# A change to a kernel

A Trainium2 kernel in raw Bass. Each change is traced through the code before it is run; then its result is given, and at the end why.

## The inputs

From the reference program:

~~~python
kernel_name = 'mk_metaformer_d1_conv_nhwc128_r4_08b6ea'
~~~

The reference program's inputs, by name, type and shape:

~~~text
x: float32 [1, 128, 128, 32]
L0_conv_Z_mask_row: float32 [1, 128, 128]
L0_conv_ln1_w: float32 [32]
L0_conv_ln1_b: float32 [32]
L0_conv_lrp_w: float32 [64, 32]
L0_conv_lrp_b: float32 [64]
L0_conv_gate_w: float32 [64, 32]
L0_conv_gate_b: float32 [64]
L0_conv_og_w: float32 [32, 32]
L0_conv_og_b: float32 [32]
L0_conv_ln2_w: float32 [32]
L0_conv_ln2_b: float32 [32]
L0_conv_op_w: float32 [32, 32]
L0_conv_out_bias: float32 [32]
L0_ffn_router_w: float32 [32, 8]
L0_ffn_router_b: float32 [8]
L0_ffn_expert_w: float32 [8, 32, 32]
L0_ffn_expert_b: float32 [8, 32]
~~~

## The kernel

This version passes the check below. Parts that the changes do not touch are left out, as marked.

~~~python
from contextlib import ExitStack
import concourse.bass as bass
from concourse import mybir
P = 128
N = 128
C = 32
E = 8
R = P // C
F1 = 4 * C
G = 8
JG = N // G
W = JG * C
CH = JG // R
PARTS = 3
KW = R * PARTS * E
LN_C_EPS = 1e-6
LN_EPS = 1e-5
ALU = mybir.AluOpType
ACT = mybir.ActivationFunctionType
F32 = mybir.dt.float32
BF16 = mybir.dt.bfloat16
AX_X = mybir.AxisListType.X
EARLY = [("w1", R * F1), ("b1", R * F1), ("ln1_w", 1), ("ln1_b", 1), ("centre", P), ("mean", P), ("ident", P),
         ("mask", N)]
LATE = [("w4", R * 2 * C), ("router", R * E), ("expert", 2 * C), ("expert_b", 2 * C), ("ln2_w", 1), ("ln2_b", 1),
        ("og_b", R * C), ("out_b", C), ("router_b", E), ("part", PARTS), ("sel", 2 * R * P), ("prio", E)]
def columns(parts):
    at, out = 0, {}
    for name, width in parts:
        out[name] = (at, width)
        at += width
    return out, at
def bass_metaformer(nc, x_k, x_i, early, late, out):
    ecol, EW = columns(EARLY)
    lcol, LW = columns(LATE)
    with ExitStack() as ctx:
        def sb(name, width, dt=F32):
            return ctx.enter_context(nc.sbuf_tensor(name, [P, width], dt))
        def sem(name):
            return ctx.enter_context(nc.semaphore(name))
        def grid(ap, inner=C):
            return ap.rearrange("p (j c) -> p j c", c=inner)
        ps = ctx.enter_context(nc.psum_tensor("ps", [P, 8, 512], F32))
        xk = sb("xk", N * C)
# ... lines 45 to 49 left out
        x1F = lr[:, 0:N * C]
        x1c = lr[:, N * C:2 * N * C]
        early_sb = sb("early_sb", EW)
# ... lines 53 to 55 left out
        gates = sb("gates", 4 * W)
        sq = sb("sq", 2 * W)
        stats = sb("stats", 4 * N)
        nmean, ssum, std, rstd = (stats[:, n * N:(n + 1) * N] for n in range(4))
        ones_b = sb("ones_b", P, BF16)
        ones_f = sb("ones_f", P)
        lnb = sb("lnb", P)
        w1in = sb("w1in", R * F1)
        wexp = sb("wexp", 2 * C)
        w1 = sb("w1m", R * F1)
# ... lines 66 to 74 left out
        logit = sb("logit", N * E)
        tk = [sb(f"tk{n}", N * E) for n in range(3)]
        pair = sb("pair", 4 * N)
        w3 = sb("w3", N * PARTS * E, BF16)
        w3F = sb("w3F", N * N // R, BF16)
        xrep = sb("xrep", R * W)
        def ecp(name):
            a, w = ecol[name]
            return early_sb[:, a:a + w]
        def lcp(name):
            a, w = lcol[name]
            return late_sb[:, a:a + w]
# ... lines 87 to 89 left out
        s_early = sem("early_loaded")
# ... lines 91 to 93 left out
        s_ones = sem("ones_ready")
        s_dve = sem("dve_step")
        s_mean = sem("mean_ready")
        s_sum = sem("sum_ready")
        s_cent = sem("centred")
        s_sq = sem("squares_ready")
        s_var = sem("variance_ready")
        s_std = sem("std_ready")
        s_lnb = sem("shift_ready")
# ... lines 103 to 122 left out
        s_gs = sem("out_gate_ready")
        s_u1 = sem("update_scaled")
# ... lines 125 to 128 left out
        s_f5 = sem("x1F_ready")
        s_c5 = sem("x1_centred")
        s_q5 = sem("x1_squares_ready")
        s_l5 = sem("logits_ready")
        s_v5 = sem("x1_sums_ready")
        s_norm = sem("logits_scaled")
        s_logit = sem("router_logits_ready")
        s_cand = sem("candidates_marked")
        s_rank = sem("candidates_ranked")
        s_rem = sem("remainder_ready")
        s_part = sem("part_ready")
        s_wt = sem("weights_transposed")
        s_wf = sem("w3F_ready")
        s_xh = sem("xhat_ready")
# ... lines 143 to 149 left out
        s_o = sem("result_T_ready")
        s_out = [sem(f"out_stored{n}") for n in range(2)]
        s_rstd = sem("rstd_ready")
        s_diff = sem("logit_difference_ready")
        s_prob = sem("probabilities_ready")
        block = ctx.enter_context(nc.Block())
        SPREAD = [2, 3, 6, 7]
        def prod(slot, n):
            return (tri, triF)[slot][:, n * W:(n + 1) * W]
        def xhat4(slot):
            return xi[:, slot * R * W:(slot + 1) * R * W]
        def w3part(n, part):
            return w3[:, :].rearrange("p (h j n e) -> p h j n e", h=2, n=PARTS, e=E)[:, n, :, part, :]
        yF = sq
        ident_b = sb("ident_b", P, BF16)
        def wait(eng, semaphore, value):
            if not isinstance(value, int) or value > 0:
                eng.wait_ge(semaphore, value)
        def groups(eng, body):
            body(0, 0)
            body(1, 1)
            with eng.Fori(1, G // 2) as turn:
                body(turn * 2, 0)
                body(turn * 2 + 1, 1)
        def ahead(eng, first, then):
            first(0, 0)
            first(1, 1)
            then(0, 0)
            first(2, 0)
            then(1, 1)
            with eng.Fori(1, G // 2 - 1) as turn:
                first(turn * 2 + 1, 1)
                then(turn * 2, 0)
                first(turn * 2 + 2, 0)
                then(turn * 2 + 1, 1)
            first(G - 1, 1)
            then(G - 2, 0)
            then(G - 1, 1)
        def far_ahead(eng, first, then):
            first(0, 0)
            first(1, 1)
            for g in range(2):
                first(g + 2, g)
                then(g, g)
            with eng.Fori(1, G // 2 - 1) as turn:
                for n in range(2):
                    first(turn * 2 + (n + 2), n)
                    then(turn * 2 + n, n)
            then(G - 2, 0)
            then(G - 1, 1)
# ... lines 200 to 214 left out
            after(G - 2, 0)
            before(G - 1, 1)
            after(G - 1, 1)
        def half(slot, p):
            b = 4 * slot + 2 * p
            return ps[:, b:b + 2, :].rearrange("p b (r f) -> p (b r) f", f=F1)
        @block.sync
        def _(sp):
            sp.dma_start(early_sb[:, :], early).then_inc(s_early, 16)
            QW = N * C // 4
            for n in range(4):
                sp.dma_start(xk[:, n * QW:(n + 1) * QW], x_k[:, n * QW:(n + 1) * QW]).then_inc(s_xk[n], 16)
            sp.dma_start(late_sb[:, :], late).then_inc(s_late, 16)
            sp.dma_start(xi[:, :], x_i).then_inc(s_xi, 16)
            def store(g, slot):
                sp.wait_ge(s_o, g + 1)
                sp.dma_start(out[:, bass.ds(g * W, W)], ering[:, slot * W:(slot + 1) * W])\
                    .then_inc(s_out[slot], 16)
            groups(sp, store)
            for stored in s_out:
                sp.wait_ge(stored, 16 * G // 2)
        @block.gpsimd
        def _(pool):
            pool.memset(ones_b[:, :], 1.0).then_inc(s_ones, 1)
            pool.memset(ones_f[:, :], 1.0).then_inc(s_ones, 1)
            QJ = N // 4
            for n in range(4):
                pool.wait_ge(s_mean, n + 1)
                v = grid(xk[:, n * QJ * C:(n + 1) * QJ * C])
                m = nmean[:, n * QJ:(n + 1) * QJ].unsqueeze(2).broadcast_to([P, QJ, C])
                pool.tensor_tensor(v, v, m, ALU.add).then_inc(s_cent, 1)
            def masked(g, slot):
                for p in range(2):
                    pool.wait_ge(s_gate, 2 * g + (p + 1))
                    v = grid(gates[:, (2 * slot + p) * W:(2 * slot + p + 1) * W], 2 * C)
                    m = mask[:, bass.ds(g * JG + 8 * p, 8)].unsqueeze(2).broadcast_to([P, 8, 2 * C])
                    pool.tensor_tensor(v, v, m, ALU.mult).then_inc(s_gm, 1)
            groups(pool, masked)
            pool.wait_ge(s_xi, 16)
            pool.wait_ge(s_trs, 4)
            pool.wait_ge(s_trd, 4)
            def residual(g, slot):
                pool.tensor_tensor(xi[:, bass.ds(g * W, W)], xi[:, bass.ds(g * W, W)],
                                   tri[:, bass.ds(g * W, W)], ALU.add).then_inc(s_res, 1)
            groups(pool, residual)
            HE = N * E // 2
            def shifted(g, slot):
                pool.wait_ge(s_u1, g + 1)
                v = grid(sq[:, slot * W:(slot + 1) * W])
                pool.tensor_tensor(v, v, cb[:, :].unsqueeze(1).broadcast_to([P, JG, C]), ALU.add)\
                    .then_inc(s_u2, 1)
            groups(pool, shifted)
            pool.wait_ge(s_rstd, 1)
            pool.wait_ge(s_l5, 2 * G)
            for n in range(2):
                v = grid(logit[:, n * HE:(n + 1) * HE], E)
                pool.tensor_tensor(v, v, rstd[:, n * N // 2:(n + 1) * N // 2].unsqueeze(2)
                                   .broadcast_to([P, N // 2, E]), ALU.mult).then_inc(s_norm, 1)
            for n in range(2):
                v = grid(logit[:, n * HE:(n + 1) * HE], E)
                pool.wait_ge(s_norm, n + 1)
                pool.tensor_tensor(v, v, lcp("router_b").unsqueeze(1).broadcast_to([P, N // 2, E]),
                                   ALU.add).then_inc(s_logit, 1)
            for at in (0, 2):
                for n in range(2):
                    v = grid(tk[at][:, n * HE:(n + 1) * HE], E)
                    pool.wait_ge(s_cand, at + n + 1)
                    pool.tensor_tensor(v, v, lcp("prio").unsqueeze(1).broadcast_to([P, N // 2, E]),
                                       ALU.mult).then_inc(s_rank, 1)
            def xhat(g, slot):
                wait(pool, s_rep, 4 * g - 4)
                pool.tensor_tensor(xhat4(slot).rearrange("p (j e c) -> p j e c", e=R, c=C),
                                   grid(x1c)[:, bass.ds(g * JG, JG), :].unsqueeze(2).broadcast_to([P, JG, R, C]),
                                   rstd[:, bass.ds(g * JG, JG)].unsqueeze(2).unsqueeze(3).broadcast_to([P, JG, R, C]),
                                   ALU.mult).then_inc(s_xh, 1)
            groups(pool, xhat)
        @block.scalar
        def _(act):
            def square_quarter(n):
                act.wait_ge(s_cent, n + 1)
                act.activation(gates_q(n), xk[:, n * 1024:(n + 1) * 1024], ACT.Square).then_inc(s_sq, 1)
            def gates_q(n):
                return gates[:, (n % 2) * 1024:(n % 2 + 1) * 1024]
            for n in range(4):
                if n >= 2:
                    act.wait_ge(s_sum, n - 1)
                square_quarter(n)
            act.wait_ge(s_var, 1)
            act.activation(std, ssum, ACT.Sqrt).then_inc(s_std, 1)
            def evacuate(g, slot):
                act.wait_ge(s_tp, g + 1)
                act.activation(fring[:, slot * W:(slot + 1) * W], ps[:, 4 * slot, :], ACT.Copy, bias=1.0).then_inc(s_xT, 1)
            def gate(p):
                def body(g, slot):
                    act.wait_ge(s_proj, 2 * g + (p + 1))
                    act.activation(grid(gates[:, (2 * slot + p) * W:(2 * slot + p + 1) * W], 2 * C),
                                   half(slot, p)[:, :, 0:2 * C], ACT.Sigmoid).then_inc(s_gate, 1)
                return body
# ... lines 313 to 317 left out
            def triF_copy(g, slot):
                act.wait_ge(s_t4, g + 1)
                act.activation(triF[:, bass.ds(g * W, W)], ps[:, slot, :], ACT.Copy).then_inc(s_f4, 1)
            def square4(g, slot):
                act.wait_ge(s_c4, g + 1)
                wait(act, s_v4, g - 1)
                act.activation(gates[:, slot * W:(slot + 1) * W], ps[:, 2 + slot, :], ACT.Square).then_inc(s_q4, 1)
            ahead(act, triF_copy, square4)
            act.wait_ge(s_var, 2)
            act.activation(std, ssum, ACT.Sqrt).then_inc(s_std, 1)
            def out_gate(g, slot):
                act.wait_ge(s_go, g + 1)
                wait(act, s_u3, g - 1)
                act.activation(grid(gates[:, slot * W:(slot + 1) * W]),
                               grid(ps[:, 4 + 2 * slot, :]),
                               ACT.Sigmoid).then_inc(s_gs, 1)
            groups(act, out_gate)
            def x1F_copy(g, slot):
                act.wait_ge(s_t5, g + 1)
                act.activation(x1F[:, bass.ds(g * W, W)], ps[:, slot, :], ACT.Copy).then_inc(s_f5, 1)
            def rc(slot):
                return ps[:, 2 + 2 * slot:4 + 2 * slot, 0:2 * R * (C + E)].rearrange("p b (j f) -> p b j f", f=C + E)
            def square5(g, slot):
                act.wait_ge(s_c5, g + 1)
                act.activation(x1c[:, bass.ds(g * W, W)].rearrange("p (b j c) -> p b j c", b=2, c=C),
                               rc(slot)[:, :, :, 0:C], ACT.Copy).then_inc(s_l5, 1)
                act.activation(logit[:, bass.ds(g * JG * E, JG * E)].rearrange("p (b j c) -> p b j c", b=2, c=E),
                               rc(slot)[:, :, :, C:C + E], ACT.Copy).then_inc(s_l5, 1)
                wait(act, s_v5, g - 1)
                act.activation(gates[:, (2 + slot) * W:(3 + slot) * W].rearrange("p (b j c) -> p b j c", b=2, c=C),
                               rc(slot)[:, :, :, 0:C], ACT.Square).then_inc(s_q5, 1)
            ahead(act, x1F_copy, square5)
            act.wait_ge(s_var, 3)
            act.activation(std, ssum, ACT.Sqrt).then_inc(s_std, 1)
            for n in range(2):
                lo, hi = n * N // 2, (n + 1) * N // 2
                act.wait_ge(s_diff, n + 1)
                act.activation(pair[:, 2 * N + lo:2 * N + hi], pair[:, N + lo:N + hi], ACT.Sigmoid,
                               scale=-1.0).then_inc(s_prob, 1)
                act.activation(pair[:, 3 * N + lo:3 * N + hi], pair[:, N + lo:N + hi], ACT.Sigmoid).then_inc(s_prob, 1)
            for part in range(PARTS):
                for n in range(2):
                    act.wait_ge(s_rem, 2 * part + n + 1)
                    act.activation(w3part(n, part), grid(tk[0][:, n * N * E // 2:(n + 1) * N * E // 2], E),
                                   ACT.Copy).then_inc(s_part, 1)
            def w3F_copy(g, slot):
                act.wait_ge(s_wt, g + 1)
                act.activation(w3F[0:KW, bass.ds(g * W, W)], ps[0:KW, slot, 0:W // 2].bitcast(BF16),
                               ACT.Copy).then_inc(s_wf, 1)
            groups(act, w3F_copy)
            def replicate(g, slot):
                for r in range(R):
                    act.wait_ge(s_rep, 4 * g + (r + 1))
                    wait(act, s_pr, 8 * g + (2 * r - 6))
                    act.activation(xrep[:, r * W:(r + 1) * W], ps[:, r % 2, :], ACT.Copy, bias=1.0).then_inc(s_xr, 1)
            def result(g, slot, stored):
                act.wait_ge(s_bk, g + 1)
                wait(act, s_out[slot], 16 * stored)
                act.activation(ering[:, slot * W:(slot + 1) * W], ps[:, 4 + slot, :], ACT.Copy).then_inc(s_o, 1)
# ... lines 377 to 389 left out
        def _(pe):
# ... lines 391 to 419 left out
            def turn_tri(g):
                for q in range(CH):
                    t = pe.transpose(ps[:, g % 2, q * P:(q + 1) * P], tri[:, g * W + q * P:g * W + (q + 1) * P], ident)
                t.then_inc(s_t4, 1)
# ... lines 424 to 446 left out
            def gate_update(g):
                if g >= 2:
                    pe.wait_ge(s_gs, g - 1)
                    pe.wait_ge(s_u1, g - 1)
                for q in range(CH):
                    chunk = triF[:, g * W + q * P:g * W + (q + 1) * P]
                    cols = slice(q * P, (q + 1) * P)
                    pe.matmul(ps[:, 4 + 2 * (g % 2), cols], chunk, w4[:, 0:P], start=True, stop=False)
                    pe.matmul(ps[:, 4 + 2 * (g % 2), cols], ones_b[:, :], bias4[:, :], start=False, stop=True)
                    m = pe.matmul(ps[:, 5 + 2 * (g % 2), cols], chunk, w4[:, P:2 * P], start=True, stop=True)
                m.then_inc(s_go, 1)
            for g in range(G):
                gate_update(g)
            def turn_x1(g):
                pe.wait_ge(s_x1, g + 1)
                for q in range(CH):
                    t = pe.transpose(ps[:, g % 2, q * P:(q + 1) * P], x1[:, g * W + q * P:g * W + (q + 1) * P], ident)
                t.then_inc(s_t5, 1)
            def centre_x1(g):
                pe.wait_ge(s_f5, g + 1)
                if g >= 2:
                    pe.wait_ge(s_q5, g - 1)
                elif g == 0:
                    pe.wait_ge(s_u1, G)
                    pe.wait_ge(s_gs, G)
                    pe.wait_ge(s_q4, G)
                for q in range(CH):
                    m = pe.matmul(ps[:, 2 + 2 * (g % 2) + q // 2, (q % 2) * R * (C + E):(q % 2 + 1) * R * (C + E)],
                                  x1F[:, g * W + q * P:g * W + (q + 1) * P], rcm[:, :], start=True, stop=True)
                m.then_inc(s_c5, 1)
            turn_x1(0)
            for g in range(G):
                if g + 1 < G:
                    if g >= 1:
                        pe.wait_ge(s_f5, g)
                    turn_x1(g + 1)
                centre_x1(g)
            pe.wait_ge(s_part, 2 * PARTS)
            for g in range(G):
                if g >= 2:
                    pe.wait_ge(s_wf, g - 1)
                for q in range(CH):
                    n = g * CH + q
# ... lines 490 to 545 left out
        def _(dve):
            steps = [0]
            def link(ins):
                steps[0] += 1
                ins.then_inc(s_dve, 1)
                dve.wait_ge(s_dve, steps[0])
            def over(small, n, inner):
                return small.unsqueeze(2).broadcast_to([P, n, inner])
# ... lines 554 to 562 left out
                link(dve.tensor_copy(part, value))
                link(dve.scalar_tensor_tensor(out=to, in0=part, scalar=sel[:, 2:3], in1=other,
                                              op0=ALU.mult, op1=ALU.add))
            dve.wait_ge(s_early, 16)
            dve.wait_ge(s_ones, 2)
            link(dve.tensor_scalar(w1in[:, :], ecp("w1"), ecp("ln1_w"), None, ALU.mult))
            dve.tensor_scalar(lnb[:, :], ecp("mean"), ecp("ln1_b"), None, ALU.mult).then_inc(s_lnb, 1)
            QJ = N // 4
            for n in range(4):
                dve.wait_ge(s_xk[n], 16)
                link(dve.tensor_reduce(ssum[:, n * QJ:(n + 1) * QJ], grid(xk[:, n * QJ * C:(n + 1) * QJ * C]),
                                       AX_X, ALU.add))
                dve.tensor_scalar(nmean[:, n * QJ:(n + 1) * QJ], ssum[:, n * QJ:(n + 1) * QJ], -1.0 / C, None,
                                  ALU.mult).then_inc(s_mean, 1)
            dve.wait_ge(s_brow, 1)
            dve.scalar_tensor_tensor(out=w1[:, :], in0=ecp("b1"), scalar=1.0 / C, in1=ps[:, 7, :],
                                     op0=ALU.mult, op1=ALU.add).then_inc(s_w1, 1)
            for n in range(4):
                dve.wait_ge(s_sq, n + 1)
                link(dve.tensor_reduce(ssum[:, n * QJ:(n + 1) * QJ],
                                       grid(gates[:, (n % 2) * 1024:(n % 2 + 1) * 1024]), AX_X, ALU.add))
                dve.engine_nop().then_inc(s_sum, 1)
            def normaliser(scale, shift, turn):
                dve.tensor_scalar(ssum, ssum, scale, shift, ALU.mult, ALU.add).then_inc(s_var, 1)
                dve.wait_ge(s_std, turn)
                link(dve.reciprocal(rstd, std))
            normaliser((1.0 + LN_EPS) / C, LN_C_EPS * LN_EPS, 1)
            def scaled(g, slot):
                wait(dve, s_tp, g - 1)
                dve.tensor_tensor(grid(ering[:, slot * W:(slot + 1) * W]), grid(xk[:, :])[:, bass.ds(g * JG, JG), :],
                                  over(rstd[:, bass.ds(g * JG, JG)], JG, C), ALU.mult).then_inc(s_xs, 1)
            def gated(g, slot):
                for p in range(2):
                    dve.wait_ge(s_gm, 2 * g + (p + 1))
                    dve.tensor_tensor(lr[:, :].rearrange("p (f i) -> p i f", i=N)[:, bass.ds(g * JG + 8 * p, 8), :],
                                      half(slot, p)[:, :, 2 * C:4 * C],
                                      grid(gates[:, (2 * slot + p) * W:(2 * slot + p + 1) * W], 2 * C),
                                      ALU.mult).then_inc(s_lr, 1)
            far_ahead(dve, scaled, gated)
            dve.wait_ge(s_late, 16)
            dve.tensor_scalar(w4in[:, :], lcp("w4"), lcp("ln2_w"), None, ALU.mult)
            link(dve.tensor_scalar(lnb[:, :], ones_f[:, :], lcp("ln2_b"), None, ALU.mult))
            dve.engine_nop().then_inc(s_lnb, 1)
            link(dve.tensor_copy(split_a[:, 0:R * C], lcp("og_b")))
            split_selected(split_a[:, 0:R * C], split_b[:, 0:R * C], part_b[:, 0:R * C], bias4[:, :])
# ... lines 608 to 613 left out
            def sums(squares, done, at):
                def body(g, slot):
                    dve.wait_ge(squares, g + 1)
                    dve.tensor_reduce(ssum[:, bass.ds(g * JG, JG)], grid(gates[:, (at + slot) * W:(at + slot + 1) * W]),
                                      AX_X, ALU.add).then_inc(done, 1)
                return body
            groups(dve, sums(s_q4, s_v4, 0))
            dve.wait_ge(s_v4, G)
            dve.tensor_scalar(ssum, ssum, 1.0 / C, LN_EPS, ALU.mult, ALU.add).then_inc(s_var, 1)
            dve.wait_ge(s_brow, 5)
            link(dve.scalar_tensor_tensor(out=wexp[:, :], in0=lcp("expert_b"), scalar=1.0 / C, in1=ps[:, 7, 0:2 * C],
                                          op0=ALU.mult, op1=ALU.add))
# ... lines 626 to 628 left out
            link(dve.tensor_copy(w4[:, P:2 * P], ps[:, 5, P:2 * P]))
            link(dve.tensor_copy(rv[:, :, 0:C], centre.rearrange("p (r c) -> p r c", c=C)))
            dve.tensor_copy(rv[:, :, C:C + E], ps[:, 6, 0:R * E].rearrange("p (r e) -> p r e", e=E)).then_inc(s_w4, 1)
            dve.wait_ge(s_std, 2)
            link(dve.reciprocal(rstd, std))
            def update(g, slot):
                dve.wait_ge(s_go, g + 1)
                wait(dve, s_x1, g - 1)
                dve.tensor_tensor(grid(sq[:, slot * W:(slot + 1) * W]),
                                  grid(ps[:, 5 + 2 * slot, :]),
                                  over(rstd[:, bass.ds(g * JG, JG)], JG, C), ALU.mult).then_inc(s_u1, 1)
            def close(g, slot):
                dve.wait_ge(s_u2, g + 1)
                dve.wait_ge(s_gs, g + 1)
                v = sq[:, slot * W:(slot + 1) * W]
                dve.tensor_tensor(v, v, gates[:, slot * W:(slot + 1) * W], ALU.mult).then_inc(s_u3, 1)
                dve.wait_ge(s_res, g + 1)
                dve.wait_ge(s_u3, g + 1)
                dve.tensor_tensor(x1[:, bass.ds(g * W, W)], v, xi[:, bass.ds(g * W, W)], ALU.add).then_inc(s_x1, 1)
            ahead(dve, update, close)
            groups(dve, sums(s_q5, s_v5, 2))
            dve.wait_ge(s_v5, G)
            normaliser(1.0 / C, LN_EPS, 3)
            dve.engine_nop().then_inc(s_rstd, 1)
            HN = N // 2
            def of(tile, n, inner=E):
                return tile[:, n * HN * inner:(n + 1) * HN * inner]
            def each(tile, n):
                return grid(of(tile, n), E)
            best, gap, p1, p2 = (pair[:, n * N:(n + 1) * N] for n in range(4))
            top = ssum
            first, rest, second = tk
            def candidates(values, largest, to, n):
                link(dve.tensor_reduce(of(largest, n, 1), each(values, n), AX_X, ALU.max))
                dve.tensor_tensor(each(to, n), each(values, n), over(of(largest, n, 1), HN, E),
                                  ALU.is_equal).then_inc(s_cand, 1)
            def pick(to, n, count):
                dve.wait_ge(s_rank, count)
                link(dve.tensor_reduce(of(top, n, 1), each(to, n), AX_X, ALU.max))
                link(dve.tensor_tensor(each(to, n), each(to, n), over(of(top, n, 1), HN, E), ALU.is_equal))
            for n in range(2):
                dve.wait_ge(s_logit, n + 1)
                candidates(logit, best, first, n)
            for n in range(2):
                pick(first, n, n + 1)
                link(dve.scalar_tensor_tensor(out=of(rest, n), in0=of(first, n), scalar=-1e30, in1=of(logit, n),
                                              op0=ALU.mult, op1=ALU.add))
                candidates(rest, gap, second, n)
            for n in range(2):
                dve.wait_ge(s_cand, 3 + n)
                dve.tensor_tensor(of(gap, n, 1), of(gap, n, 1), of(best, n, 1), ALU.subtract).then_inc(s_diff, 1)
            for n in range(2):
                pick(second, n, n + 3)
            for n in range(2):
                dve.wait_ge(s_prob, 2 * n + 2)
                link(dve.tensor_tensor(each(first, n), each(first, n), over(of(p1, n, 1), HN, E), ALU.mult))
                link(dve.tensor_tensor(each(second, n), each(second, n), over(of(p2, n, 1), HN, E), ALU.mult))
                dve.tensor_tensor(of(first, n), of(first, n), of(second, n), ALU.add).then_inc(s_rem, 1)
            for part in range(PARTS - 1):
                for n in range(2):
                    dve.wait_ge(s_part, 2 * part + n + 1)
                    dve.tensor_tensor(each(first, n), each(first, n), w3part(n, part), ALU.subtract).then_inc(s_rem, 1)
            def products(g, slot):
                wait(dve, s_y, g - 1)
                for r in range(R):
                    dve.wait_ge(s_xr, 4 * g + (r + 1))
                    for h in range(2):
                        n = 2 * r + h
                        dve.wait_ge(s_wb, 8 * g + (n + 1))
                        dve.tensor_tensor(prod(slot, n), ps[:, SPREAD[n % 4], :], xrep[:, r * W:(r + 1) * W],
                                          ALU.mult).then_inc(s_pr, 1)
            def add_x1(g, slot):
                dve.wait_ge(s_y, g + 1)
                wait(dve, s_bk, g - 1)
                dve.tensor_tensor(yF[:, slot * W:(slot + 1) * W], ps[:, 4 + slot, :],
                                  x1F[:, bass.ds(g * W, W)], ALU.add).then_inc(s_yf, 1)
            ahead(dve, products, add_x1)
_OUT = ((1, N, N, C), "float32")
def kernel(**inputs):
# ... lines 708 to 713 left out
    def blocks(m):
        out = _np.zeros((R, m.shape[0], R, m.shape[1]), f32)
        for r in range(R):
            out[r, :, r, :] = m
        return out.reshape(R * m.shape[0], R * m.shape[1])
    def rows(v, times=1):
        return _np.tile(v, times)[None, :].repeat(P, axis=0)
    def column(v):
        return _np.tile(v, R)[:, None]
    ident = _np.eye(P, dtype=f32)
    centre = blocks(_np.eye(C, dtype=f32) - _np.full((C, C), 1.0 / C, f32))
    part = _np.eye(P, PARTS, dtype=f32)
# ... lines 726 to 730 left out
    prio = rows(_np.arange(E, 0, -1).astype(f32))
    fields = {
        "w1": blocks(_np.concatenate([a["gate_w"].T, a["lrp_w"].T], axis=1)),
        "b1": blocks(_np.tile(_np.concatenate([a["gate_b"], a["lrp_b"]]), (C, 1))),
# ... lines 735 to 753 left out
    args = [nc.dram_tensor(n, v.shape, _mybir.dt.from_np(v.dtype), kind="ExternalInput").ap()
            for n, v in arrays.items()]
    out = nc.dram_tensor("out_0", (N, N * C), _mybir.dt.from_np(_np.dtype(_OUT[1])), kind="ExternalOutput").ap()
# ... lines 757 to 760 left out
~~~

## The check

Each version is built for the chip and then run in the instruction-level simulator with its race detector on. The run must end, and the outputs must be finite and agree with the reference within bounds. A version can fail by a data race, a semaphore race, a deadlock, NaN or inf, wrong values, a read of memory that it has not written, or a refusal by the build. The simulator fills memory that was never written with NaN and refuses most reads of bytes that still belong to an earlier tile.

## Change 1, to the kernel above

~~~diff
--- before.py
+++ after.py
@@ -95,7 +95,7 @@
         s_dve = sem("dve_step")
         s_mean = sem("mean_ready")
         s_sum = sem("sum_ready")
-        s_cent = sem("centred")
+        s_cent = [sem(f"centred{n}") for n in range(4)]
         s_sq = sem("squares_ready")
         s_var = sem("variance_ready")
         s_std = sem("std_ready")
@@ -131,12 +131,13 @@
         s_q5 = sem("x1_squares_ready")
         s_l5 = sem("logits_ready")
         s_v5 = sem("x1_sums_ready")
-        s_norm = sem("logits_scaled")
-        s_logit = sem("router_logits_ready")
-        s_cand = sem("candidates_marked")
-        s_rank = sem("candidates_ranked")
-        s_rem = sem("remainder_ready")
-        s_part = sem("part_ready")
+        s_cand, s_rank, s_diff, s_prob, s_rem, s_part = (
+            [sem(f"{name}{n}") for n in range(2)] for name in
+            ("candidates_marked", "candidates_ranked", "logit_difference_ready", "probabilities_ready",
+             "remainder_ready", "part_ready"))
+        s_rstd1 = sem("mixer_rstd_ready")
+        s_var5 = sem("x1_variance_ready")
+        s_std5 = sem("x1_std_ready")
         s_wt = sem("weights_transposed")
         s_wf = sem("w3F_ready")
         s_xh = sem("xhat_ready")
@@ -150,8 +151,6 @@
         s_o = sem("result_T_ready")
         s_out = [sem(f"out_stored{n}") for n in range(2)]
         s_rstd = sem("rstd_ready")
-        s_diff = sem("logit_difference_ready")
-        s_prob = sem("probabilities_ready")
         block = ctx.enter_context(nc.Block())
         SPREAD = [2, 3, 6, 7]
         def prod(slot, n):
@@ -186,8 +185,6 @@
             then(G - 2, 0)
             then(G - 1, 1)
         def far_ahead(eng, first, then):
-            first(0, 0)
-            first(1, 1)
             for g in range(2):
                 first(g + 2, g)
                 then(g, g)
@@ -215,15 +212,23 @@
             after(G - 2, 0)
             before(G - 1, 1)
             after(G - 1, 1)
+        QJ = N // 4
+        HN = N // 2
+        X1_LAG = 2
+        def centre_quarter(eng, n):
+            v = grid(xk[:, n * QJ * C:(n + 1) * QJ * C])
+            m = nmean[:, n * QJ:(n + 1) * QJ].unsqueeze(2).broadcast_to([P, QJ, C])
+            return eng.tensor_tensor(v, v, m, ALU.add)
         def half(slot, p):
             b = 4 * slot + 2 * p
             return ps[:, b:b + 2, :].rearrange("p b (r f) -> p (b r) f", f=F1)
         @block.sync
         def _(sp):
-            sp.dma_start(early_sb[:, :], early).then_inc(s_early, 16)
             QW = N * C // 4
             for n in range(4):
                 sp.dma_start(xk[:, n * QW:(n + 1) * QW], x_k[:, n * QW:(n + 1) * QW]).then_inc(s_xk[n], 16)
+                if n == 1:
+                    sp.dma_start(early_sb[:, :], early).then_inc(s_early, 16)
             sp.dma_start(late_sb[:, :], late).then_inc(s_late, 16)
             sp.dma_start(xi[:, :], x_i).then_inc(s_xi, 16)
             def store(g, slot):
@@ -237,12 +242,9 @@
         def _(pool):
             pool.memset(ones_b[:, :], 1.0).then_inc(s_ones, 1)
             pool.memset(ones_f[:, :], 1.0).then_inc(s_ones, 1)
-            QJ = N // 4
-            for n in range(4):
-                pool.wait_ge(s_mean, n + 1)
-                v = grid(xk[:, n * QJ * C:(n + 1) * QJ * C])
-                m = nmean[:, n * QJ:(n + 1) * QJ].unsqueeze(2).broadcast_to([P, QJ, C])
-                pool.tensor_tensor(v, v, m, ALU.add).then_inc(s_cent, 1)
+            for n in (1, 2):
+                pool.wait_ge(s_mean, n)
+                centre_quarter(pool, n).then_inc(s_cent[n], 1)
             def masked(g, slot):
                 for p in range(2):
                     pool.wait_ge(s_gate, 2 * g + (p + 1))
@@ -257,30 +259,19 @@
                 pool.tensor_tensor(xi[:, bass.ds(g * W, W)], xi[:, bass.ds(g * W, W)],
                                    tri[:, bass.ds(g * W, W)], ALU.add).then_inc(s_res, 1)
             groups(pool, residual)
-            HE = N * E // 2
             def shifted(g, slot):
                 pool.wait_ge(s_u1, g + 1)
                 v = grid(sq[:, slot * W:(slot + 1) * W])
                 pool.tensor_tensor(v, v, cb[:, :].unsqueeze(1).broadcast_to([P, JG, C]), ALU.add)\
                     .then_inc(s_u2, 1)
             groups(pool, shifted)
-            pool.wait_ge(s_rstd, 1)
-            pool.wait_ge(s_l5, 2 * G)
             for n in range(2):
-                v = grid(logit[:, n * HE:(n + 1) * HE], E)
-                pool.tensor_tensor(v, v, rstd[:, n * N // 2:(n + 1) * N // 2].unsqueeze(2)
-                                   .broadcast_to([P, N // 2, E]), ALU.mult).then_inc(s_norm, 1)
-            for n in range(2):
-                v = grid(logit[:, n * HE:(n + 1) * HE], E)
-                pool.wait_ge(s_norm, n + 1)
-                pool.tensor_tensor(v, v, lcp("router_b").unsqueeze(1).broadcast_to([P, N // 2, E]),
-                                   ALU.add).then_inc(s_logit, 1)
-            for at in (0, 2):
-                for n in range(2):
-                    v = grid(tk[at][:, n * HE:(n + 1) * HE], E)
-                    pool.wait_ge(s_cand, at + n + 1)
-                    pool.tensor_tensor(v, v, lcp("prio").unsqueeze(1).broadcast_to([P, N // 2, E]),
-                                       ALU.mult).then_inc(s_rank, 1)
+                for at in (0, 2):
+                    v = grid(tk[at][:, n * HN * E:(n + 1) * HN * E], E)
+                    pool.wait_ge(s_cand[n], at // 2 + 1)
+                    pool.tensor_tensor(v, v, lcp("prio").unsqueeze(1).broadcast_to([P, HN, E]),
+                                       ALU.mult).then_inc(s_rank[n], 1)
+            pool.wait_ge(s_rstd, 2)
             def xhat(g, slot):
                 wait(pool, s_rep, 4 * g - 4)
                 pool.tensor_tensor(xhat4(slot).rearrange("p (j e c) -> p j e c", e=R, c=C),
@@ -291,16 +282,17 @@
         @block.scalar
         def _(act):
             def square_quarter(n):
-                act.wait_ge(s_cent, n + 1)
-                act.activation(gates_q(n), xk[:, n * 1024:(n + 1) * 1024], ACT.Square).then_inc(s_sq, 1)
-            def gates_q(n):
-                return gates[:, (n % 2) * 1024:(n % 2 + 1) * 1024]
-            for n in range(4):
-                if n >= 2:
-                    act.wait_ge(s_sum, n - 1)
-                square_quarter(n)
-            act.wait_ge(s_var, 1)
-            act.activation(std, ssum, ACT.Sqrt).then_inc(s_std, 1)
+                act.wait_ge(s_cent[n], 1)
+                wait(act, s_sum, n - 1)
+                act.activation(gates[:, (n % 2) * QJ * C:(n % 2 + 1) * QJ * C], xk[:, n * QJ * C:(n + 1) * QJ * C],
+                               ACT.Square).then_inc(s_sq, 1)
+            def root(n, ready, done, count):
+                act.wait_ge(ready, count)
+                act.activation(std[:, n * HN:(n + 1) * HN], ssum[:, n * HN:(n + 1) * HN], ACT.Sqrt).then_inc(done, 1)
+            for n in range(2):
+                square_quarter(2 * n)
+                square_quarter(2 * n + 1)
+                root(n, s_var, s_std, n + 1)
             def evacuate(g, slot):
                 act.wait_ge(s_tp, g + 1)
                 act.activation(fring[:, slot * W:(slot + 1) * W], ps[:, 4 * slot, :], ACT.Copy, bias=1.0).then_inc(s_xT, 1)
@@ -323,48 +315,63 @@
                 wait(act, s_v4, g - 1)
                 act.activation(gates[:, slot * W:(slot + 1) * W], ps[:, 2 + slot, :], ACT.Square).then_inc(s_q4, 1)
             ahead(act, triF_copy, square4)
-            act.wait_ge(s_var, 2)
-            act.activation(std, ssum, ACT.Sqrt).then_inc(s_std, 1)
+            for n in range(2):
+                root(n, s_var, s_std, 3 + n)
             def out_gate(g, slot):
                 act.wait_ge(s_go, g + 1)
                 wait(act, s_u3, g - 1)
                 act.activation(grid(gates[:, slot * W:(slot + 1) * W]),
                                grid(ps[:, 4 + 2 * slot, :]),
                                ACT.Sigmoid).then_inc(s_gs, 1)
-            groups(act, out_gate)
             def x1F_copy(g, slot):
                 act.wait_ge(s_t5, g + 1)
-                act.activation(x1F[:, bass.ds(g * W, W)], ps[:, slot, :], ACT.Copy).then_inc(s_f5, 1)
-            def rc(slot):
-                return ps[:, 2 + 2 * slot:4 + 2 * slot, 0:2 * R * (C + E)].rearrange("p b (j f) -> p b j f", f=C + E)
+                act.activation(x1F[:, g * W:(g + 1) * W], ps[:, slot, :], ACT.Copy).then_inc(s_f5, 1)
+            rc = ps[:, 2:4, 0:2 * R * (C + E)].rearrange("p b (j f) -> p b j f", f=C + E)
             def square5(g, slot):
                 act.wait_ge(s_c5, g + 1)
-                act.activation(x1c[:, bass.ds(g * W, W)].rearrange("p (b j c) -> p b j c", b=2, c=C),
-                               rc(slot)[:, :, :, 0:C], ACT.Copy).then_inc(s_l5, 1)
-                act.activation(logit[:, bass.ds(g * JG * E, JG * E)].rearrange("p (b j c) -> p b j c", b=2, c=E),
-                               rc(slot)[:, :, :, C:C + E], ACT.Copy).then_inc(s_l5, 1)
+                act.activation(x1c[:, g * W:(g + 1) * W].rearrange("p (b j c) -> p b j c", b=2, c=C),
+                               rc[:, :, :, 0:C], ACT.Copy).then_inc(s_l5, 1)
+                act.activation(logit[:, g * JG * E:(g + 1) * JG * E].rearrange("p (b j c) -> p b j c", b=2, c=E),
+                               rc[:, :, :, C:C + E], ACT.Copy).then_inc(s_l5, 1)
                 wait(act, s_v5, g - 1)
                 act.activation(gates[:, (2 + slot) * W:(3 + slot) * W].rearrange("p (b j c) -> p b j c", b=2, c=C),
-                               rc(slot)[:, :, :, 0:C], ACT.Square).then_inc(s_q5, 1)
-            ahead(act, x1F_copy, square5)
-            act.wait_ge(s_var, 3)
-            act.activation(std, ssum, ACT.Sqrt).then_inc(s_std, 1)
-            for n in range(2):
-                lo, hi = n * N // 2, (n + 1) * N // 2
-                act.wait_ge(s_diff, n + 1)
+                               rc[:, :, :, 0:C], ACT.Square).then_inc(s_q5, 1)
+            for t in range(G + X1_LAG + 1):
+                if t < G:
+                    out_gate(t, t % 2)
+                if t == G:
+                    root(0, s_var5, s_std5, 1)
+                if X1_LAG <= t < G + X1_LAG:
+                    x1F_copy(t - X1_LAG, (t - X1_LAG) % 2)
+                if t > X1_LAG:
+                    square5(t - X1_LAG - 1, (t - X1_LAG - 1) % 2)
+            root(1, s_var5, s_std5, 2)
+            def probabilities(n):
+                lo, hi = n * HN, (n + 1) * HN
+                act.wait_ge(s_diff[n], 1)
                 act.activation(pair[:, 2 * N + lo:2 * N + hi], pair[:, N + lo:N + hi], ACT.Sigmoid,
-                               scale=-1.0).then_inc(s_prob, 1)
-                act.activation(pair[:, 3 * N + lo:3 * N + hi], pair[:, N + lo:N + hi], ACT.Sigmoid).then_inc(s_prob, 1)
+                               scale=-1.0).then_inc(s_prob[n], 1)
+                act.activation(pair[:, 3 * N + lo:3 * N + hi], pair[:, N + lo:N + hi], ACT.Sigmoid)\
+                   .then_inc(s_prob[n], 1)
+            def round_part(n, part):
+                act.wait_ge(s_rem[n], part + 1)
+                act.activation(w3part(n, part), grid(tk[0][:, n * HN * E:(n + 1) * HN * E], E),
+                               ACT.Copy).then_inc(s_part[n], 1)
+            def w3F_copy(g):
+                act.wait_ge(s_wt, g + 1)
+                act.activation(w3F[0:KW, g * W:(g + 1) * W], ps[0:KW, g % 2, 0:W // 2].bitcast(BF16),
+                               ACT.Copy).then_inc(s_wf, 1)
+            probabilities(0)
+            round_part(0, 0)
+            round_part(0, 1)
+            probabilities(1)
+            round_part(0, 2)
+            for g in range(G // 2):
+                w3F_copy(g)
             for part in range(PARTS):
-                for n in range(2):
-                    act.wait_ge(s_rem, 2 * part + n + 1)
-                    act.activation(w3part(n, part), grid(tk[0][:, n * N * E // 2:(n + 1) * N * E // 2], E),
-                                   ACT.Copy).then_inc(s_part, 1)
-            def w3F_copy(g, slot):
-                act.wait_ge(s_wt, g + 1)
-                act.activation(w3F[0:KW, bass.ds(g * W, W)], ps[0:KW, slot, 0:W // 2].bitcast(BF16),
-                               ACT.Copy).then_inc(s_wf, 1)
-            groups(act, w3F_copy)
+                round_part(1, part)
+            for g in range(G // 2, G):
+                w3F_copy(g)
             def replicate(g, slot):
                 for r in range(R):
                     act.wait_ge(s_rep, 4 * g + (r + 1))
@@ -455,8 +462,6 @@
                     pe.matmul(ps[:, 4 + 2 * (g % 2), cols], ones_b[:, :], bias4[:, :], start=False, stop=True)
                     m = pe.matmul(ps[:, 5 + 2 * (g % 2), cols], chunk, w4[:, P:2 * P], start=True, stop=True)
                 m.then_inc(s_go, 1)
-            for g in range(G):
-                gate_update(g)
             def turn_x1(g):
                 pe.wait_ge(s_x1, g + 1)
                 for q in range(CH):
@@ -464,25 +469,25 @@
                 t.then_inc(s_t5, 1)
             def centre_x1(g):
                 pe.wait_ge(s_f5, g + 1)
-                if g >= 2:
-                    pe.wait_ge(s_q5, g - 1)
-                elif g == 0:
-                    pe.wait_ge(s_u1, G)
-                    pe.wait_ge(s_gs, G)
+                wait(pe, s_q5, g)
+                if g == 0:
                     pe.wait_ge(s_q4, G)
                 for q in range(CH):
-                    m = pe.matmul(ps[:, 2 + 2 * (g % 2) + q // 2, (q % 2) * R * (C + E):(q % 2 + 1) * R * (C + E)],
+                    m = pe.matmul(ps[:, 2 + q // 2, (q % 2) * R * (C + E):(q % 2 + 1) * R * (C + E)],
                                   x1F[:, g * W + q * P:g * W + (q + 1) * P], rcm[:, :], start=True, stop=True)
                 m.then_inc(s_c5, 1)
-            turn_x1(0)
+            for t in range(G + X1_LAG + 1):
+                if t < G:
+                    gate_update(t)
+                if X1_LAG <= t < G + X1_LAG:
+                    g = t - X1_LAG
+                    wait(pe, s_f5, g - 1)
+                    turn_x1(g)
+                if t > X1_LAG:
+                    centre_x1(t - X1_LAG - 1)
             for g in range(G):
-                if g + 1 < G:
-                    if g >= 1:
-                        pe.wait_ge(s_f5, g)
-                    turn_x1(g + 1)
-                centre_x1(g)
-            pe.wait_ge(s_part, 2 * PARTS)
-            for g in range(G):
+                if g % (G // 2) == 0:
+                    pe.wait_ge(s_part[g // (G // 2)], PARTS)
                 if g >= 2:
                     pe.wait_ge(s_wf, g - 1)
                 for q in range(CH):
@@ -563,30 +568,46 @@
                 link(dve.tensor_copy(part, value))
                 link(dve.scalar_tensor_tensor(out=to, in0=part, scalar=sel[:, 2:3], in1=other,
                                               op0=ALU.mult, op1=ALU.add))
-            dve.wait_ge(s_early, 16)
-            dve.wait_ge(s_ones, 2)
-            link(dve.tensor_scalar(w1in[:, :], ecp("w1"), ecp("ln1_w"), None, ALU.mult))
-            dve.tensor_scalar(lnb[:, :], ecp("mean"), ecp("ln1_b"), None, ALU.mult).then_inc(s_lnb, 1)
-            QJ = N // 4
-            for n in range(4):
+            def sum_quarter(n):
                 dve.wait_ge(s_xk[n], 16)
                 link(dve.tensor_reduce(ssum[:, n * QJ:(n + 1) * QJ], grid(xk[:, n * QJ * C:(n + 1) * QJ * C]),
                                        AX_X, ALU.add))
-                dve.tensor_scalar(nmean[:, n * QJ:(n + 1) * QJ], ssum[:, n * QJ:(n + 1) * QJ], -1.0 / C, None,
-                                  ALU.mult).then_inc(s_mean, 1)
+                m = dve.tensor_scalar(nmean[:, n * QJ:(n + 1) * QJ], ssum[:, n * QJ:(n + 1) * QJ], -1.0 / C, None,
+                                      ALU.mult)
+                if n in (1, 2):
+                    m.then_inc(s_mean, 1)
+                else:
+                    link(m)
+                    centre_quarter(dve, n).then_inc(s_cent[n], 1)
+            def sum_squares(n):
+                dve.wait_ge(s_sq, n + 1)
+                dve.tensor_reduce(ssum[:, n * QJ:(n + 1) * QJ], grid(gates[:, (n % 2) * QJ * C:(n % 2 + 1) * QJ * C]),
+                                  AX_X, ALU.add).then_inc(s_sum, 1)
+            def variance(n, scale, shift, done):
+                link(dve.tensor_scalar(half_of(ssum, n), half_of(ssum, n), scale, shift, ALU.mult, ALU.add))
+                dve.engine_nop().then_inc(done, 1)
+            def half_of(stat, n):
+                return stat[:, n * HN:(n + 1) * HN]
+            def normaliser(n, ready, count, done):
+                dve.wait_ge(ready, count)
+                dve.reciprocal(half_of(rstd, n), half_of(std, n)).then_inc(done, 1)
+                dve.wait_ge(done, count)
+            sum_quarter(0)
+            sum_quarter(1)
+            dve.wait_ge(s_early, 16)
+            link(dve.tensor_scalar(w1in[:, :], ecp("w1"), ecp("ln1_w"), None, ALU.mult))
+            dve.tensor_scalar(lnb[:, :], ecp("mean"), ecp("ln1_b"), None, ALU.mult).then_inc(s_lnb, 1)
+            sum_quarter(2)
+            sum_squares(0)
+            sum_quarter(3)
+            sum_squares(1)
+            first_norm = ((1.0 + LN_EPS) / C, LN_C_EPS * LN_EPS)
+            dve.wait_ge(s_sum, 2)
+            variance(0, *first_norm, s_var)
             dve.wait_ge(s_brow, 1)
             dve.scalar_tensor_tensor(out=w1[:, :], in0=ecp("b1"), scalar=1.0 / C, in1=ps[:, 7, :],
                                      op0=ALU.mult, op1=ALU.add).then_inc(s_w1, 1)
-            for n in range(4):
-                dve.wait_ge(s_sq, n + 1)
-                link(dve.tensor_reduce(ssum[:, n * QJ:(n + 1) * QJ],
-                                       grid(gates[:, (n % 2) * 1024:(n % 2 + 1) * 1024]), AX_X, ALU.add))
-                dve.engine_nop().then_inc(s_sum, 1)
-            def normaliser(scale, shift, turn):
-                dve.tensor_scalar(ssum, ssum, scale, shift, ALU.mult, ALU.add).then_inc(s_var, 1)
-                dve.wait_ge(s_std, turn)
-                link(dve.reciprocal(rstd, std))
-            normaliser((1.0 + LN_EPS) / C, LN_C_EPS * LN_EPS, 1)
+            normaliser(0, s_std, 1, s_rstd1)
             def scaled(g, slot):
                 wait(dve, s_tp, g - 1)
                 dve.tensor_tensor(grid(ering[:, slot * W:(slot + 1) * W]), grid(xk[:, :])[:, bass.ds(g * JG, JG), :],
@@ -598,6 +619,13 @@
                                       half(slot, p)[:, :, 2 * C:4 * C],
                                       grid(gates[:, (2 * slot + p) * W:(2 * slot + p + 1) * W], 2 * C),
                                       ALU.mult).then_inc(s_lr, 1)
+            scaled(0, 0)
+            scaled(1, 1)
+            sum_squares(2)
+            sum_squares(3)
+            dve.wait_ge(s_sum, 4)
+            variance(1, *first_norm, s_var)
+            normaliser(1, s_std, 2, s_rstd1)
             far_ahead(dve, scaled, gated)
             dve.wait_ge(s_late, 16)
             dve.tensor_scalar(w4in[:, :], lcp("w4"), lcp("ln2_w"), None, ALU.mult)
@@ -619,7 +647,8 @@
                 return body
             groups(dve, sums(s_q4, s_v4, 0))
             dve.wait_ge(s_v4, G)
-            dve.tensor_scalar(ssum, ssum, 1.0 / C, LN_EPS, ALU.mult, ALU.add).then_inc(s_var, 1)
+            for n in range(2):
+                variance(n, 1.0 / C, LN_EPS, s_var)
             dve.wait_ge(s_brow, 5)
             link(dve.scalar_tensor_tensor(out=wexp[:, :], in0=lcp("expert_b"), scalar=1.0 / C, in1=ps[:, 7, 0:2 * C],
                                           op0=ALU.mult, op1=ALU.add))
@@ -629,8 +658,8 @@
             link(dve.tensor_copy(w4[:, P:2 * P], ps[:, 5, P:2 * P]))
             link(dve.tensor_copy(rv[:, :, 0:C], centre.rearrange("p (r c) -> p r c", c=C)))
             dve.tensor_copy(rv[:, :, C:C + E], ps[:, 6, 0:R * E].rearrange("p (r e) -> p r e", e=E)).then_inc(s_w4, 1)
-            dve.wait_ge(s_std, 2)
-            link(dve.reciprocal(rstd, std))
+            for n in range(2):
+                normaliser(n, s_std, 3 + n, s_rstd1)
             def update(g, slot):
                 dve.wait_ge(s_go, g + 1)
                 wait(dve, s_x1, g - 1)
@@ -645,12 +674,15 @@
                 dve.wait_ge(s_res, g + 1)
                 dve.wait_ge(s_u3, g + 1)
                 dve.tensor_tensor(x1[:, bass.ds(g * W, W)], v, xi[:, bass.ds(g * W, W)], ALU.add).then_inc(s_x1, 1)
-            ahead(dve, update, close)
-            groups(dve, sums(s_q5, s_v5, 2))
-            dve.wait_ge(s_v5, G)
-            normaliser(1.0 / C, LN_EPS, 3)
-            dve.engine_nop().then_inc(s_rstd, 1)
-            HN = N // 2
+            def sums5(g):
+                sums(s_q5, s_v5, 2)(g, g % 2)
+            for t in range(G + 1):
+                if t < G:
+                    update(t, t % 2)
+                if t > 0:
+                    close(t - 1, (t - 1) % 2)
+                if t > X1_LAG + 1:
+                    sums5(t - X1_LAG - 2)
             def of(tile, n, inner=E):
                 return tile[:, n * HN * inner:(n + 1) * HN * inner]
             def each(tile, n):
@@ -661,33 +693,54 @@
             def candidates(values, largest, to, n):
                 link(dve.tensor_reduce(of(largest, n, 1), each(values, n), AX_X, ALU.max))
                 dve.tensor_tensor(each(to, n), each(values, n), over(of(largest, n, 1), HN, E),
-                                  ALU.is_equal).then_inc(s_cand, 1)
+                                  ALU.is_equal).then_inc(s_cand[n], 1)
             def pick(to, n, count):
-                dve.wait_ge(s_rank, count)
+                dve.wait_ge(s_rank[n], count)
                 link(dve.tensor_reduce(of(top, n, 1), each(to, n), AX_X, ALU.max))
                 link(dve.tensor_tensor(each(to, n), each(to, n), over(of(top, n, 1), HN, E), ALU.is_equal))
-            for n in range(2):
-                dve.wait_ge(s_logit, n + 1)
+            def first_candidates(n):
+                link(dve.tensor_tensor(each(logit, n), each(logit, n), over(half_of(rstd, n), HN, E), ALU.mult))
+                link(dve.tensor_tensor(each(logit, n), each(logit, n),
+                                       lcp("router_b").unsqueeze(1).broadcast_to([P, HN, E]), ALU.add))
                 candidates(logit, best, first, n)
-            for n in range(2):
-                pick(first, n, n + 1)
+            def second_candidates(n):
+                pick(first, n, 1)
                 link(dve.scalar_tensor_tensor(out=of(rest, n), in0=of(first, n), scalar=-1e30, in1=of(logit, n),
                                               op0=ALU.mult, op1=ALU.add))
                 candidates(rest, gap, second, n)
-            for n in range(2):
-                dve.wait_ge(s_cand, 3 + n)
-                dve.tensor_tensor(of(gap, n, 1), of(gap, n, 1), of(best, n, 1), ALU.subtract).then_inc(s_diff, 1)
-            for n in range(2):
-                pick(second, n, n + 3)
-            for n in range(2):
-                dve.wait_ge(s_prob, 2 * n + 2)
+                dve.wait_ge(s_cand[n], 2)
+                dve.tensor_tensor(of(gap, n, 1), of(gap, n, 1), of(best, n, 1), ALU.subtract).then_inc(s_diff[n], 1)
+            def weigh(n):
+                dve.wait_ge(s_prob[n], 2)
                 link(dve.tensor_tensor(each(first, n), each(first, n), over(of(p1, n, 1), HN, E), ALU.mult))
                 link(dve.tensor_tensor(each(second, n), each(second, n), over(of(p2, n, 1), HN, E), ALU.mult))
-                dve.tensor_tensor(of(first, n), of(first, n), of(second, n), ALU.add).then_inc(s_rem, 1)
-            for part in range(PARTS - 1):
-                for n in range(2):
-                    dve.wait_ge(s_part, 2 * part + n + 1)
-                    dve.tensor_tensor(each(first, n), each(first, n), w3part(n, part), ALU.subtract).then_inc(s_rem, 1)
+                dve.tensor_tensor(of(first, n), of(first, n), of(second, n), ALU.add).then_inc(s_rem[n], 1)
+            def remainder(n, part):
+                dve.wait_ge(s_part[n], part + 1)
+                dve.tensor_tensor(each(first, n), each(first, n), w3part(n, part), ALU.subtract).then_inc(s_rem[n], 1)
+            sums5(G - 5)
+            dve.wait_ge(s_v5, G // 2 + 0)
+            variance(0, 1.0 / C, LN_EPS, s_var5)
+            sums5(G - 4)
+            normaliser(0, s_std5, 1, s_rstd)
+            first_candidates(0)
+            sums5(G - 3)
+            sums5(G - 2)
+            second_candidates(0)
+            sums5(G - 1)
+            dve.wait_ge(s_v5, G)
+            variance(1, 1.0 / C, LN_EPS, s_var5)
+            pick(second, 0, 2)
+            normaliser(1, s_std5, 2, s_rstd)
+            first_candidates(1)
+            weigh(0)
+            remainder(0, 0)
+            second_candidates(1)
+            remainder(0, 1)
+            pick(second, 1, 2)
+            weigh(1)
+            remainder(1, 0)
+            remainder(1, 1)
             def products(g, slot):
                 wait(dve, s_y, g - 1)
                 for r in range(R):
~~~

### Trace

1. The hunks in order.
- Semaphores: `s_cent` becomes four. `s_cand`, `s_rank`, `s_diff`, `s_prob`, `s_rem`, `s_part` become one per half. `s_rstd1`, `s_var5`, `s_std5` are new; `s_norm`, `s_logit` go.
- `far_ahead` loses its first two calls.
- `QJ`, `HN`, `X1_LAG = 2`, `centre_quarter` are new in the outer scope.
- Sync: `early_sb` loads after xk quarter 1.
- Pool: it centres quarters 1 and 2 only, leaves logit scaling, ranks per half, waits `s_rstd` 2 before `xhat`.
- Scalar: square roots by half; out_gate, x1F_copy and square5 in one loop; `rc` fixed to banks 2 and 3; routing by half.
- PE: gate_update, turn_x1, centre_x1 in one lagged loop; `s_part` by half.
- DVE: quarters, halves, `sums5` inside the update/close loop, then a hand-ordered tail. The `s_ones` wait is gone.

2. First LN: can the new order stall? DVE does `sum_quarter(0)`, `(1)`, `(2)`; quarters 0 and 3 are centred on DVE after two linked operations, while 1 and 2 raise `s_mean` to 1 and 2 for Pool. `square_quarter(2)` needs `s_sum` 1, `square_quarter(3)` needs 2. Scalar stops at `root(0, ...)` for `s_var` 1, which follows `sum_squares(1)`; that needs only `s_sq` 2. Then `s_std` 1 releases `normaliser(0, s_std, 1, s_rstd1)`. No cycle.

3. Is `xk` centred when `scaled(0, 0)` and `scaled(1, 1)` read j 0 to 31? `s_cent[0]` gates the square, and DVE waited `s_sq` 1 in `sum_squares(0)`. Closed. They use only half 0 of `rstd`; half 1 is ready before `far_ahead`, through `dve.wait_ge(done, count)` with count 2.

4. The removed `dve.wait_ge(s_ones, 2)`: who orders `ones_f` before DVE reads it for `lnb`? Pool writes it before its centring of quarter 1. `s_cent[1]` leads to `s_sq` 2, which DVE waits. Each Q7 core finishes its share in order, and completion covers all eight, so the memset is finished. The late `early_sb` is covered by `dve.wait_ge(s_early, 16)` before `w1in`; `mask` is read after `s_gate`, downstream of `s_w1`.

5. Second LN: `s_var` goes to 3 and 4, `s_std` to 3 and 4, `s_rstd1` to 3 and 4. Each wait matches its count. `std` is rewritten only after both first reciprocals were waited.

6. Merged PE loop, banks: gate_update uses 4 to 7, turn_x1 uses 0 and 1, centre_x1 uses 2 and 3. `wait(pe, s_q5, g)` holds centre_x1(g) until square5(g-1) has read banks 2 and 3. `s_q4` G protects the older contents at g 0. turn_x1(g) waits `s_f5` g-1, so bank g % 2 is drained. No two engines meet there. The out gates use gates slots 0 and 1, square5 uses 2 and 3.

7. The DVE loop by hand. `for t in range(G + 1)` gives t 0 to 8. `if t > X1_LAG + 1` means t > 3, and the argument is `t - X1_LAG - 2`, which is t - 4.
- t 4: sums5(0), `s_v5` 1.
- t 6: sums5(2), `s_v5` 3.
- t 7: sums5(3), `s_v5` 4.
- t 8: sums5(4), `s_v5` 5.

The tail then begins `sums5(G - 5)`, which is sums5(3), and later `sums5(G - 4)`, sums5(4). Both groups are therefore summed twice. Does t 8 stall first? sums5(4) needs `s_q5` 5, from Scalar's t 7, where x1F_copy(5) needs turn_x1(5) and `s_x1` 6. close(5) ran at DVE t 6. It does not stall.

8. Is the repeated sums5(3) harmful? It reads gates slot 3. The next writer there is square5(5), in Scalar's t 8, but Scalar first does `root(0, s_var5, s_std5, 1)`. `s_var5` 1 comes after the repeated sum and a linked variance on DVE. The read is ordered, and ssum gets the same numbers. Only the count changes: `s_v5` is 6.

9. Is the repeated sums5(4) harmful? It reads gates slot 2 after variance(0) was signalled, raising `s_v5` to 7. The next writer of slot 2 is square5(6), with `wait(act, s_v5, g - 1)`, at least 5. The loop's own sums5(4) already met that. Between them Scalar runs root(0), x1F_copy(6), square5(5), x1F_copy(7); PE's turn_x1(7) waits `s_x1` 8, from close(7), before the tail. None of these waits for the repeated sum. The write to slot 2 and that read are unordered.

10. The surplus spreads. square5(7) writes slot 3 and waits `s_v5` 6, met by the repeated sums5(3). The slot 3 reader that must finish first is sums5(5), whose increment is the eighth. It stands after `normaliser(0, ...)` and `first_candidates(0)`. Its own wait, `s_q5` 6, does not hold Scalar back. So square5(7) may overwrite group 5's squares before or during their sum. This follows from the counts alone.

11. Before variance(1): increments after sums5(5), (6), (7) are 8, 9, 10. `dve.wait_ge(s_v5, G)` is met by sums5(5), yet `variance(1, ...)` reads the ssum columns sums5(7) just wrote. `pick(second...)` comes later, so nothing separates writer and reader. The Trainium skill's VectorE page says the DRAIN does not make a same-engine read after write safe without a semaphore. This is a third missing order.

12. Other places. Are logits ready for first_candidates(0)? `s_q5` 4 follows both copies of groups 0 to 3 on Scalar's FIFO queue. Rank counts are 1 and 2 per half, probability counts 2 per half, part counts 1 to 3 per half; pick and weigh match them. `s_rstd` 2 before `xhat` covers both halves. All increments of `s_v5` come from one engine in order, so which increment meets a wait is fixed; the fault is which access it fails to cover. Hidden PE lines for later banks do not alter this.

13. Ranking: no stall arises on the traced path, and operands fit their engines. Three orders are missing: square5(6) against the second sums5(4), square5(7) against sums5(5), and variance(1) against sums5(7). A detector following semaphore order should report a race on `gates` first. Wrong values would be the later consequence.

Verdict before the run: it fails with a data race (chance of passing: 3 in 100).

### Result

The version failed with a data race.

~~~text
RaceCondition: Single-core race (core 0)
READ(stats) without proper synchronization with prior op WRITE(stats) which is DVE instruction #115, but this READ is only synchronized with DVE instructions through #112.
Prior Instruction I-1885 : DVE TensorReduce wait:S[x1_squares_ready]>=4 out=[dt.float32@stats_set+176:[[512, 128], [1, 16]]] in=[dt.float32@gates_set+1536:[[2048, 128], [32, 16], [1, 32]]] op=AluOpType.add axis=AxisListType.X  update:S[x1_sums_ready]++1
Current Instruction I-1887 : DVE TensorScalarPtr wait:S[x1_sums_ready]>=4 out=[dt.float32@stats_set+128:[[512, 128], [1, 64]]] in=[dt.float32@stats_set+128:[[512, 128], [1, 64]], 0.03125, 0.00001] op0=AluOpType.mult reverse0=False op1=AluOpType.add reverse1=False apply_transpose=False is_tensor_scalar_addr=False is_scalar_tensor_tensor=False is_tensor_tensor_scan=False negate_second_output=False  update:S[dve_step]++1
~~~

## Trying a fix

The message sets I-1885, the sum into `stats` columns 176 to 191 (`ssum` of group 3, from `gates` column 1536, wait `s_q5` 4), against I-1887, `variance(0, ...)`, which reads columns 128 to 191 after `s_v5` 4. Step 7 counted the loop right: t 4 to 8 runs sums5(0) to sums5(4). Step 8 was wrong to call the repeat ordered. The tail's `sums5(G - 5)` sums group 3 again as DVE #115 and is increment six, while count 4 comes from the loop's sum; DVE is synchronised only through #112. `sums5(G - 4)` is the same slip and lets `s_v5` reach `G` at sums5(5), as steps 9 to 11 say. Each group must be summed once, so that increment g + 1 stands for group g. Dropping both tail repeats leaves the loop's traced progress as it is; shortening the loop instead would also serve.

~~~diff
--- before.py
+++ after.py
@@ -719,8 +719,6 @@
                 dve.wait_ge(s_part[n], part + 1)
                 dve.tensor_tensor(each(first, n), each(first, n), w3part(n, part), ALU.subtract).then_inc(s_rem[n], 1)
-            sums5(G - 5)
             dve.wait_ge(s_v5, G // 2 + 0)
             variance(0, 1.0 / C, LN_EPS, s_var5)
-            sums5(G - 4)
             normaliser(0, s_std5, 1, s_rstd)
             first_candidates(0)
~~~

With the loop at groups 0 to 4 and the tail at 5, 6 and 7, `s_v5` ends at 8. Count 4 covers `ssum` half 0, count 8 covers sums5(7), and square5(6) and square5(7) wait for the true last readers of their slots. sums5(4) needs only square5(4), which precedes `root(0, s_var5, s_std5, 1)`, so no cycle appears. The remaining risk is a second fault in the routing tail or in left-out PE lines that this race hid. Chance of passing: 87 in 100.

The patched version passed the check.

The run confirms that no race remains once each group is summed once; the patched version was not run on a chip. It cures the fault. It gives up the tail place of `sums5(4)` between `variance(0, ...)` and `normaliser(0, ...)`. The try's "wrong to call the repeat ordered" is too wide: the `gates` read was ordered, the `ssum` write was not.

## Why change 1 failed

The deciding rule is in the message: queue order on DVE does not cover a read of what an earlier DVE instruction wrote; a counted wait or an explicit drain must cover that write. Before the change, `groups(dve, sums(s_q5, s_v5, 2))` ran once per group, and `dve.wait_ge(s_v5, G)` covered all eight sums before `normaliser`.

On a chip, a stale read in the reported pair would likely return the same sums. In the pair of step 11, wrong variances are possible there (not run).

The trace in hindsight. The forecast of a data race was right; step 7 decided it by finding groups 3 and 4 summed twice.

Step 8 is false in "Only the count changes". Its "The read is ordered" holds for gates slot 3: the link after `variance(0, ...)` waits for a later DVE instruction, and so for the repeat too, before `s_var5` rises and releases Scalar. Step 13 is false: "Three orders are missing" omits the reported pair, and "a race on `gates` first" should be stats.

Steps 9 to 11 recount correctly: 7 for the repeated group 4 sum, then 8, 9, 10. The patched version has none of those three faults, since its waits for 5, 6 and 8 are met by groups 4, 5 and 7. The result does not test them in the failing version.

To carry over. When counted work on one semaphore is split between a loop and a hand-written tail, list every call and its increment, then check that each wait, same-engine ones included, cannot be met before the last access it must cover has finished. A repeated call that writes equal values still needs its own ordering.
